# Per-entry selection of weights and destinations in the experts stage, with the matching waits on row reloads, weight reloads and result scaling

A Trainium2 kernel in raw Bass, reviewed for correctness before it was run.

## The reference

~~~python
import numpy as np
import jax
import jax.numpy as jnp
def _softmax(x, axis=-1):
    return jax.nn.softmax(x, axis=axis)
def _gelu(x):
    return jax.nn.gelu(x, approximate=True)
def _silu(x):
    return jax.nn.silu(x)
def _sigmoid(x):
    return jax.nn.sigmoid(x)
def _layernorm(x, axis=-1, eps=1e-05):
    m = jnp.mean(x, axis=axis, keepdims=True)
    v = jnp.var(x, axis=axis, keepdims=True)
    return (x - m) / jnp.sqrt(v + eps)
def _scatter_add(tgt, idx, src, axis=0):
    return tgt.at[idx].add(src)
def _segment_sum(src, seg, n):
    return jax.ops.segment_sum(src, seg, n)
kernel_name = 'mk_decoder_postln_d1_seqx_r4_b8bfa3'
def setup_inputs(seed: int=0):
    np.random.seed(seed)
    _w = jnp.asarray
    def _rec_inputs():
        import jax
        import jax.numpy as jnp
        _rk = jax.random.key(seed)
        x = 7.22e-05 + 1 * jax.random.normal(jax.random.fold_in(_rk, 1), (4, 512, 256), jnp.float32)
        _lenS = 512 - jax.random.randint(jax.random.fold_in(_rk, 7), (4,), 0, max(1, 512 // 4) + 1, jnp.int32)
        _lenS2 = 512 - jax.random.randint(jax.random.fold_in(_rk, 8), (4,), 0, max(1, 512 // 4) + 1, jnp.int32)
        _ctx_1024P = jax.random.normal(jax.random.fold_in(_rk, 11), (4, 16, 256), jnp.float32)
        _ctx_1024c = jax.random.dirichlet(jax.random.fold_in(_rk, 511), 0.3 * jnp.ones((16,), jnp.float32), (4, 512))
        _ctx_1024t = jnp.einsum('bsk,bkd->bsd', _ctx_1024c, _ctx_1024P)
        _ctx_1024t = _ctx_1024t * jax.lax.rsqrt(jnp.mean(jnp.square(_ctx_1024t)) + 1e-12) * 0.953939
        ctx_1024 = -0.000514642 + 1.00011 * (_ctx_1024t + 0.3 * jax.random.normal(jax.random.fold_in(_rk, 611), (4, 512, 256), jnp.float32))
        return (x, ctx_1024)
    x, ctx_1024 = _rec_inputs()
    def _L0_attn_setup():
        import jax, jax.numpy as jnp
        import numpy as np
        D_MODEL = 256
        NUM_HEADS = 16
        HEAD_DIM = D_MODEL // NUM_HEADS
        key = jax.random.key(seed)
        ks = jax.random.split(key, 5)
        B, S = (1, 1024)
        scale = 0.02
        return {'x': jax.random.normal(ks[0], (B, S, D_MODEL), dtype=jnp.float32), 'w_q': jax.random.normal(ks[1], (D_MODEL, D_MODEL), dtype=jnp.float32) * scale, 'w_k': jax.random.normal(ks[2], (D_MODEL, D_MODEL), dtype=jnp.float32) * scale, 'w_v': jax.random.normal(ks[3], (D_MODEL, D_MODEL), dtype=jnp.float32) * scale, 'w_o': jax.random.normal(ks[4], (D_MODEL, D_MODEL), dtype=jnp.float32) * scale}
    _L0_attn_all = _L0_attn_setup()
    _L0_attn_in = {k: v for k, v in _L0_attn_all.items() if k in ('w_q', 'w_k', 'w_v', 'w_o')}
    del _L0_attn_all
    def _L0_xattn_setup():
        import jax, jax.numpy as jnp
        import numpy as np
        B, L_ENC, L_DEC, D = (16, 128, 128, 256)
        key = jax.random.key(seed)
        k1, k2, k3, k4, k5, k6 = jax.random.split(key, 6)
        encoder_hc = jax.random.normal(k1, (B, L_ENC, D), dtype=jnp.float32)
        decoder_hq = jax.random.normal(k2, (B, L_DEC, D), dtype=jnp.float32)
        w_sim = jax.random.normal(k3, (3 * D,), dtype=jnp.float32) * 0.02
        b_sim = jax.random.normal(k4, (1,), dtype=jnp.float32) * 0.02
        W_qv = jax.random.normal(k5, (4 * D, D), dtype=jnp.float32) * 0.02
        b_qv = jax.random.normal(k6, (D,), dtype=jnp.float32) * 0.02
        return {'encoder_hc': encoder_hc, 'decoder_hq': decoder_hq, 'w_sim': w_sim, 'b_sim': b_sim, 'W_qv': W_qv, 'b_qv': b_qv}
    _L0_xattn_all = _L0_xattn_setup()
    _L0_xattn_in = {k: v for k, v in _L0_xattn_all.items() if k in ('w_sim', 'b_sim', 'W_qv', 'b_qv')}
    del _L0_xattn_all
    def _L0_ffn_setup():
        import jax, jax.numpy as jnp
        import numpy as np
        NUM_EXPERTS = 160
        TOP_K = 8
        ROUTED_SCALE = 2.5
        HIDDEN = 256
        INTER = 128
        key = jax.random.key(seed)
        ks = jax.random.split(key, 7)
        B, S = (1, 512)
        return {'hidden_states': jax.random.normal(ks[0], (B, S, HIDDEN), dtype=jnp.float32), 'router_w': jax.random.normal(ks[1], (NUM_EXPERTS, HIDDEN), dtype=jnp.float32) * 0.02, 'expert_bias': jnp.zeros((NUM_EXPERTS,), dtype=jnp.float32), 'w_gate': jax.random.normal(ks[2], (NUM_EXPERTS, INTER, HIDDEN), dtype=jnp.float32) * 0.02, 'w_down': jax.random.normal(ks[3], (NUM_EXPERTS, HIDDEN, INTER), dtype=jnp.float32) * 0.02, 'w_gate_shared': jax.random.normal(ks[4], (INTER, HIDDEN), dtype=jnp.float32) * 0.02, 'w_down_shared': jax.random.normal(ks[5], (HIDDEN, INTER), dtype=jnp.float32) * 0.02}
    _L0_ffn_all = _L0_ffn_setup()
    _L0_ffn_in = {k: v for k, v in _L0_ffn_all.items() if k in ('router_w', 'expert_bias', 'w_gate', 'w_down', 'w_gate_shared', 'w_down_shared')}
    del _L0_ffn_all
    return {'x': x, 'ctx_1024': ctx_1024, 'L0_attn_w_q': _L0_attn_in['w_q'], 'L0_attn_w_k': _L0_attn_in['w_k'], 'L0_attn_w_v': _L0_attn_in['w_v'], 'L0_attn_w_o': _L0_attn_in['w_o'], 'L0_xattn_w_sim': _L0_xattn_in['w_sim'], 'L0_xattn_b_sim': _L0_xattn_in['b_sim'], 'L0_xattn_W_qv': _L0_xattn_in['W_qv'], 'L0_xattn_b_qv': _L0_xattn_in['b_qv'], 'L0_ffn_router_w': _L0_ffn_in['router_w'], 'L0_ffn_expert_bias': _L0_ffn_in['expert_bias'], 'L0_ffn_w_gate': _L0_ffn_in['w_gate'], 'L0_ffn_w_down': _L0_ffn_in['w_down'], 'L0_ffn_w_gate_shared': _L0_ffn_in['w_gate_shared'], 'L0_ffn_w_down_shared': _L0_ffn_in['w_down_shared']}
def reference(x, ctx_1024, L0_attn_w_q, L0_attn_w_k, L0_attn_w_v, L0_attn_w_o, L0_xattn_w_sim, L0_xattn_b_sim, L0_xattn_W_qv, L0_xattn_b_qv, L0_ffn_router_w, L0_ffn_expert_bias, L0_ffn_w_gate, L0_ffn_w_down, L0_ffn_w_gate_shared, L0_ffn_w_down_shared):
    import jax
    import jax.numpy as jnp
    def _L0_attn_ref(x, w_q, w_k, w_v, w_o):
        import jax, jax.numpy as jnp
        import numpy as np
        D_MODEL = 256
        NUM_HEADS = 16
        HEAD_DIM = D_MODEL // NUM_HEADS
        B, S, _ = x.shape
        q = x @ w_q.T
        k = x @ w_k.T
        v = x @ w_v.T
        q = q.reshape(B, S, NUM_HEADS, HEAD_DIM)
        k = k.reshape(B, S, NUM_HEADS, HEAD_DIM)
        v = v.reshape(B, S, NUM_HEADS, HEAD_DIM)
        scale = HEAD_DIM ** (-0.5)
        scores = jnp.einsum('bqhd,bkhd->bhqk', q, k) * scale
        weights = jax.nn.softmax(scores, axis=-1)
        out = jnp.einsum('bhqk,bkhd->bqhd', weights, v)
        concat = out.reshape(B, S, D_MODEL)
        return concat @ w_o.T
    def _L0_xattn_ref(encoder_hc, decoder_hq, w_sim, b_sim, W_qv, b_qv):
        import jax, jax.numpy as jnp
        import numpy as np
        B, L_ENC, L_DEC, D = (16, 128, 128, 256)
        d = encoder_hc.shape[-1]
        w1, w2, w3 = (w_sim[:d], w_sim[d:2 * d], w_sim[2 * d:])
        Sim = (encoder_hc @ w1)[:, :, None] + (decoder_hq @ w2)[:, None, :] + jnp.einsum('bid,bjd->bij', encoder_hc * w3, decoder_hq) + b_sim[0]
        A = jax.nn.softmax(Sim, axis=2)
        hq_hat = jnp.einsum('bij,bjd->bid', A, decoder_hq)
        Batt = jax.nn.softmax(jnp.max(Sim, axis=2), axis=1)
        hc_bar = jnp.einsum('bi,bid->bd', Batt, encoder_hc)[:, None, :]
        hc_hat = jnp.broadcast_to(hc_bar, encoder_hc.shape)
        feats = jnp.concatenate([encoder_hc, hq_hat, encoder_hc * hq_hat, encoder_hc * hc_hat], axis=-1)
        hcq = feats @ W_qv + b_qv
        return hcq
    def _L0_ffn_ref(hidden_states, router_w, expert_bias, w_gate, w_down, w_gate_shared, w_down_shared):
        import jax, jax.numpy as jnp
        import numpy as np
        NUM_EXPERTS = 160
        TOP_K = 8
        ROUTED_SCALE = 2.5
        HIDDEN = 256
        INTER = 128
        B, S, H = hidden_states.shape
        x = hidden_states.reshape(-1, H)
        T = x.shape[0]
        logits = x @ router_w.T + expert_bias[None, :]
        probs = jax.nn.sigmoid(logits)
        top_w, top_idx = jax.lax.top_k(probs, TOP_K)
        top_w = top_w / (jnp.sum(top_w, axis=-1, keepdims=True) + 1e-09)
        top_w = top_w * ROUTED_SCALE
        combine = jnp.zeros((T, NUM_EXPERTS), dtype=x.dtype)
        combine = combine.at[jnp.arange(T)[:, None], top_idx].set(top_w)
        h1 = jax.nn.silu(jnp.einsum('th,eih->eti', x, w_gate))
        h1w = h1 * combine.T[:, :, None]
        routed = jnp.einsum('eti,ehi->th', h1w, w_down)
        shared = jax.nn.silu(x @ w_gate_shared.T) @ w_down_shared.T
        return (routed + shared).reshape(B, S, H)
    x = _layernorm(x + _L0_attn_ref(x, L0_attn_w_q, L0_attn_w_k, L0_attn_w_v, L0_attn_w_o), axis=-1)
    x = _layernorm(x + _L0_xattn_ref(x, ctx_1024, L0_xattn_w_sim, L0_xattn_b_sim, L0_xattn_W_qv, L0_xattn_b_qv), axis=-1)
    x = _layernorm(x + _L0_ffn_ref(x, L0_ffn_router_w, L0_ffn_expert_bias, L0_ffn_w_gate, L0_ffn_w_down, L0_ffn_w_gate_shared, L0_ffn_w_down_shared), axis=-1)
    return x
_drawn_inputs = setup_inputs
def setup_inputs(seed=0):
    import zlib
    import numpy as np
    out = dict(_drawn_inputs(seed))
    spreads = {'L0_ffn_expert_bias': (0.0, 0.335)}
    factors = {'L0_attn_w_q': 8.0,
     'L0_attn_w_k': 8.0,
     'L0_attn_w_v': 8.0,
     'L0_attn_w_o': 8.0,
     'L0_xattn_b_qv': 2.835}
    for name, (base, spread) in spreads.items():
        noise = np.random.default_rng([zlib.crc32(name.encode()), seed]).standard_normal(out[name].shape)
        drawn = base * np.exp(spread * noise) if base else spread * noise
        out[name] = jnp.asarray(drawn.astype(out[name].dtype))
    for name, factor in factors.items():
        out[name] = (out[name] * factor).astype(out[name].dtype)
    return out
~~~

## The kernel before

This version passed the check below.

Parts that the change does not touch are left out, as marked.

~~~python
from contextlib import ExitStack
import concourse.bass as bass
from concourse import mybir
F32 = mybir.dt.float32
F32R = mybir.dt.float32r
BF16 = mybir.dt.bfloat16
I32 = mybir.dt.int32
U32 = mybir.dt.uint32
ALU = mybir.AluOpType
ACT = mybir.ActivationFunctionType
AX = mybir.AxisListType.X
P = 128
B, S, D = 4, 512, 256
DC = D // P
TT = S // P
HEADS, DH = 16, 16
HG = 4
NG = HEADS // HG
STEPS = B * NG
EXPERTS, TOP_K, INTER = 160, 8, 128
TOKENS = B * S
ROUTED_SCALE = 2.5
UNIT = P
UNITS = TOKENS * TOP_K // (P + 1) + 1
LATER = EXPERTS * P
POOL_ROWS = LATER + UNITS * UNIT
FILLS = 32
FILL_ROWS = POOL_ROWS // (FILLS * P)
assert FILLS * FILL_ROWS * P == POOL_ROWS
CODES = D + TOP_K
NAMES = CODES + TOP_K
ROW = NAMES + TOP_K
FAR = float(1 << 17)
BIG = float(1 << 20)
PAIRS, TWINS, ONES = 4, 3, 3
SHORTS, SHORT = 2 * TWINS, P // 2
KINDS = "tpopt" + "opopt"
RING_E = PAIRS + TWINS + ONES
WEIGHTS_E = PAIRS + SHORTS + ONES
PAGES_E = 2 * PAIRS + TWINS + ONES
assert (PAIRS, TWINS, ONES) == tuple(KINDS.count(own) for own in "pto")
HALVES = 2
ENTRIES_OF = (range(0, 5), range(5, RING_E))
PAIRS_IN, TWINS_IN, ONES_IN = (tuple(KINDS[own.start:own.stop].count(kind) for own in ENTRIES_OF) for kind in "pto")
WEIGHTS_IN, PAGES_IN = (tuple(p * PAIRS_IN[h] + t * TWINS_IN[h] + ONES_IN[h] for h in range(HALVES)) for p, t in ((1, 2), (2, 1)))
LOADS_IN = tuple(PAGES_IN[h] + TWINS_IN[h] for h in range(HALVES))
WEIGHTS_OF, PAGES_OF = (tuple(slice(sum(own[:h]), sum(own[:h + 1])) for h in range(HALVES)) for own in (WEIGHTS_IN, PAGES_IN))
PAGES = EXPERTS + UNITS
EXPERTS_AT, PAGES_AT, LISTED = (0, 8), (16, 32), 48
assert WEIGHTS_IN[0] <= EXPERTS_AT[1] and WEIGHTS_IN[1] <= PAGES_AT[0] - EXPERTS_AT[1] and max(LOADS_IN) <= 16
TURN = 3
TURNS = 18
BODIES = 1 + TURN * TURNS
COLUMNS = 9
THIRDS, SIXTHS = 342, 171
assert PAIRS == 4 and ONES == TURN == 3 and SHORTS == 6
SHORT_BANK = 6
HALF_OF = tuple(int(j >= ENTRIES_OF[1].start) for j in range(RING_E))
# ... lines 59 to 63 left out
EXPERTS_FOR, PAGES_FOR, LOADS_FOR = (tuple(columns(j, dict(zip("pto", sizes))) for j in range(RING_E))
                                     for sizes in ((1, 2, 1), (2, 1, 1), (2, 2, 1)))
PLACE_OF = tuple(PAGES_OF[HALF_OF[j]].start + PAGES_FOR[j].start for j in range(RING_E))
WEIGHTS_FOR = tuple(range(WEIGHTS_OF[HALF_OF[j]].start + EXPERTS_FOR[j].start, WEIGHTS_OF[HALF_OF[j]].start + EXPERTS_FOR[j].stop)
                    for j in range(RING_E))
LN_EPS = 1e-5
SIMILAR = (4, 5, 2, 3)
RANKS, TOTAL = 0, 5
GATES = (3, 2, 1, 6)
SHARES = (2, 6, 0, 4)
SHARED_AFTER = (2, 4, 4, 4)
RING = 4
HALF = P // 2
def repeated(ap, at, count):
    shape = list(ap.shape)
    return ap.unsqueeze(at).broadcast_to(shape[:at] + [count] + shape[at:])
class At:
# ... lines 81 to 87 left out
    def group(self, count):
        return self.i * (self.ring // count) + self.k // count
    def uses(self):
        return self.i + (self.k // self.ring + 1)
    def within(self, count):
# ... lines 93 to 111 left out
def attend(nc, xt, wq, wk, wv, ident_d, Q, K, qd, kd, od, fill, pool, pool_filled, prefetch, first_heads):
    NE = TT * HG
    NT = 3
    TILE_PAIRS = TT * HG // 2
    NP = 4
    TURNED = 1
    BANK = [(k + (k >= 4) + (k >= 6)) % NT for k in range(NE)]
    BEFORE = [None] * 3 + [0, 2, 3, 4, 5, None, 6, 7, 8, 9, 10, 11, 12]
    UPFRONT = 2
    main = lambda u: slice(HALF * u, HALF * (u + 1))
    with ExitStack() as ctx:
        sb = lambda n, s, d=F32: ctx.enter_context(nc.sbuf_tensor(n, s, d))
        sem = lambda n: ctx.enter_context(nc.semaphore(n))
        V = sb("a_v", [P, B, TT, HEADS * 2 * DH])
        mx = sb("a_mx", [P, RING, TT, P])
        ident = sb("a_ident", [P, P])
        E = sb("a_e", [P, NE, S])
# ... lines 129 to 133 left out
        psS = ctx.enter_context(nc.psum_tensor("a_psS", [P, 2, 2, S], F32))
        psT = ctx.enter_context(nc.psum_tensor("a_psT", [P, NT, S], F32))
        psO = ctx.enter_context(nc.psum_tensor("a_psO", [P, S], F32))
# ... lines 137 to 153 left out
        LOADS = 10
        LAST = STEPS + 3
# ... lines 156 to 158 left out
        def _(sp):
            sp.dma_start(Wq, wq).then_inc(w_in[0], 16)
            sp.dma_start(xT[:, 0], xt[0]).then_inc(x_in[0], 16)
            sp.dma_start(Wk, wk).then_inc(w_in[1], 16)
            sp.dma_start(Wv, wv).then_inc(w_in[2], 16)
            for b in range(1, B):
                sp.dma_start(xT[:, b], xt[b]).then_inc(x_in[b], 16)
            sp.dma_start(ident[:], ident_d).then_inc(const_in, 16)
            def store_parts(b):
                for n in range(NP):
                    to = (qd, kd)[n // 2][2 * b + n % 2].rearrange("s e h g q -> s (e h g) q")
                    for part, (src, done) in enumerate(((hi, hi_done), (lo, lo_done))):
                        sp.wait_ge(done, NP * b + n + 1)
                        sp.dma_start(to[part], src[:, n].bitcast(F32)).then_inc(part_stored[n], 16)
            def load(at):
                if at.fixed and at.n % NG == 0 and at.n < RING + 1:
                    for n in range(NP):
                        sp.wait_ge(part_stored[n], 16 * 2 * (1 if at.n == 0 else B))
                if not at.first(RING):
                    sp.wait_ge(rescored, NE * (at.n - (RING - 1)))
# ... lines 179 to 233 left out
        def _(pe):
# ... lines 235 to 240 left out
            def project_part(b, n, bank):
                pe.wait_ge(x_in[b], 16)
                pe.wait_ge(w_in[n // 2], 16)
                for c in range(DC):
# ... lines 245 to 281 left out
            def turn_maxima(at):
# ... lines 283 to 288 left out
                for qt in range(TT):
                    last = nc.tensor.transpose(psT[:, TURNED, qt * P:(qt + 1) * P], mx[:, at.slot, qt], ident[:])
                last.then_inc(turned, 1)
            def rescore(at, k):
                m, g = at.back(-1), at.back(1)
# ... lines 294 to 329 left out
            def step(at):
# ... lines 331 to 337 left out
                if scoring:
                    pe.wait_ge(group_in[at.slot], 16 * LOADS * at.uses())
                for i in range(TILE_PAIRS):
                    if finishing:
# ... lines 342 to 363 left out
        def _(act):
# ... lines 365 to 377 left out
            def shift(at):
                act.wait_ge(turned, at.n + 1)
                nc.scalar.activation(Q[main(1), at.slot, 0::2], repeated(psT[main(1), TURNED], 1, 2), ACT.Copy,
                                     scale=-1.0).then_inc(shifted0, 1)
            def copy_values(at):
                act.wait_ge(weighed, TT * (at.n + 1))
# ... lines 384 to 386 left out
            def step(at):
# ... lines 388 to 394 left out
                for i in range(NE):
                    if finishing:
                        act.wait_ge(rescored, f.n * NE + (i + 1))
                        if not f.first() and i % HG == 0:
                            act.wait_ge(weighed, f.n * TT - (TT - 1 - i // HG))
                        nc.scalar.activation(E[:, i], psT[:, BANK[i]], ACT.Exp, scale=DH ** -0.5).then_inc(expd, 1)
                    if ending and i == 1:
                        copy_values(g)
# ... lines 403 to 408 left out
        def _(dve):
# ... lines 410 to 415 left out
            def divide(at):
# ... lines 417 to 421 left out
                dve.wait_ge(inverted, at.n + 1)
                nc.vector.tensor_tensor(On[:], o[:, :, :, 0:DH], repeated(inv[:], 3, DH), ALU.mult).then_inc(divided, 1)
            def shift(at):
                dve.wait_ge(turned, at.n + 1)
                nc.vector.tensor_scalar(Q[main(0), at.slot, 1::2], repeated(psT[main(0), TURNED], 1, 2), -1.0, None,
                                        ALU.mult).then_inc(shifted1, 1)
            def step(at):
                for i in range(TILE_PAIRS):
                    if at.first(B - UPFRONT) and i < NP:
                        split(UPFRONT + at.n, i)
                    if at.within(STEPS):
# ... lines 433 to 436 left out
                        nc.vector.tensor_reduce(mx[:, at.slot, qt, 2 * DH * pair::HALF], psS[:, pair], AX,
                                                ALU.max).then_inc(maxed, 1)
                    if at.back(1).within(STEPS) and i == (0 if at.back(2).within(STEPS) else TILE_PAIRS - 1):
                        shift(at.back(1))
# ... lines 441 to 459 left out
MAGIC = float(0x5F3759DF)
# ... lines 461 to 493 left out
CONSTS = {"ident": P, "below": P, "far": EXPERTS, "home": EXPERTS, "expert": EXPERTS, "entry": 2, "slot": TOP_K * TT}
COL = {}
for _name, _n in CONSTS.items():
    COL[_name] = slice(sum(CONSTS[k] for k in COL), sum(CONSTS[k] for k in COL) + _n)
N_CONST = sum(CONSTS.values())
class MixInputs:
    def __init__(self, nc, ctx, consts, wo, wqv, wr, w, cols, rowsb, x, ctx_t, ctx_r):
        sb = lambda n, s: ctx.enter_context(nc.sbuf_tensor(n, s, F32))
# ... lines 502 to 506 left out
        self.O, self.o_in = sb("m_o", [P, TT, D]), ctx.enter_context(nc.semaphore("m_o_in"))
        self.X, self.CT, self.CR = sb("m_x", [P, TT, D]), sb("m_ct", [P, DC, S]), sb("m_cr", [P, TT, D])
        self.const_in, self.weights_in, self.x_in, self.ct_in, self.cr_in = (
            ctx.enter_context(nc.semaphore(f"m_{n}")) for n in ("const_in", "weights_in", "x_in", "ct_in", "cr_in"))
# ... lines 511 to 515 left out
    def load(self, sp):
        consts, wo, wqv, wr, w, cols, rowsb, x, ctx_t, ctx_r = self.sources
        for dst, src in ((self.C, consts), (self.Wo, wo), (self.Cols, cols), (self.Rb, rowsb)):
            sp.dma_start(dst[:], src).then_inc(self.const_in, 16)
        sp.dma_start(self.X[:], x[0]).then_inc(self.x_in, 16)
        sp.dma_start(self.CT[:], ctx_t[0]).then_inc(self.ct_in, 16)
        sp.dma_start(self.CR[:], ctx_r[0]).then_inc(self.cr_in, 16)
        for dst, src in ((self.Wqv, wqv), (self.Wr, wr), (self.Ws, w[EXPERTS])):
            sp.dma_start(dst[:], src).then_inc(self.weights_in, 16)
def mix(nc, inputs, x, ctx_t, ctx_r, od, rows, place, dispatch, last_sent, tables, w, pool, pool_filled, spent):
    with ExitStack() as ctx:
        sb = lambda n, s, d=F32: ctx.enter_context(nc.sbuf_tensor(n, s, d))
        sem = lambda n: ctx.enter_context(nc.semaphore(n))
        C, Wo, Wqv, Wr, Ws, Cols, Rb = (
            inputs.C, inputs.Wo, inputs.Wqv, inputs.Wr, inputs.Ws, inputs.Cols, inputs.Rb)
        X, CT, CR = inputs.X, inputs.CT, inputs.CR
# ... lines 532 to 536 left out
        OT = sb("m_ot", [P, DC, S])
# ... lines 538 to 540 left out
        A, AT = sb("m_a", [P, TT, S]), sb("m_at", [P, TT, S])
        GS, XS = A, inputs.tokens()
# ... lines 543 to 574 left out
        ps = ctx.enter_context(nc.psum_tensor("m_ps", [P, 8, S], F32))
# ... lines 576 to 597 left out
        def _(sp):
            def load_a(b):
                sp.wait_ge(o_turned, b)
                inputs.load_heads(sp, od[b])
                sp.wait_ge(projected, TT * b)
                sp.dma_start(X[:], x[b]).then_inc(x_in, 16)
            def load_b(b):
                sp.wait_ge(similar, TT * b)
# ... lines 606 to 618 left out
            for r in range(2):
                sp.wait_ge(sent[r], (B - r) // 2 * (16 * TT * TOP_K))
            sp.wait_ge(shared_added, B)
            sp.wait_ge(last_sent, 16 * TT * TOP_K)
            for j in ENTRIES_OF[0]:
                tables.load_rows(sp, pool, j, first_pages)
        @block.gpsimd
        def _(pool_eng):
# ... lines 627 to 650 left out
            for r in range(2):
                pool_eng.wait_ge(sent[r], (B - r) // 2 * (16 * TT * TOP_K))
        @block.tensor
        def _(pe):
# ... lines 655 to 668 left out
            def project_heads(b):
                pe.wait_ge(ot_done, b + 1)
                pe.wait_ge(x_in, b * 16 + 16)
                h = two(2)
                for t in range(TT):
# ... lines 674 to 807 left out
        def _(act):
# ... lines 809 to 828 left out
            def step(n, part_b, part_c, part_a):
                tile = lambda t: n * TT + (t + 1)
                if part_b:
# ... lines 832 to 835 left out
                    def scale_row(i):
                        act.wait_ge(row_inverted, tile(i))
                        nc.scalar.activation(A[:, i], A[:, i], ACT.Copy, scale=rinv[:, i:i + 1]).then_inc(row_scaled, 1)
                    def copy_row(i):
                        act.wait_ge(row_turned, tile(i))
# ... lines 841 to 881 left out
        def _(dve):
            dve.wait_ge(const_in, 16 * 4)
            dve.wait_ge(ones_set, 3)
            nc.vector.tensor_copy(slots[:], C[:, COL["slot"]].rearrange("p (t k) -> p t k", t=TT)).then_inc(state_set, 1)
            for state in (count[:], held[:], last_shift[:]):
                nc.vector.memset(state, 0.0).then_inc(state_set, 1)
# ... lines 888 to 909 left out
            def step(n, part_b, part_c, part_a):
# ... lines 911 to 1116 left out
                def fill_tables():
# ... lines 1118 to 1124 left out
                    for h in range(HALVES):
# ... lines 1126 to 1145 left out
                        for i in range(2):
                            do(nc.vector.tensor_scalar(names[:, :, :, i], in_pairs(0)[:, :, pairs_to_here:pairs_to_here + pairs_here],
                                                       -1.0, float(EXPERTS), ALU.mult, ALU.add))
                        twin_at = slice(first + 2 * pairs_here, first + 2 * pairs_here + twins_here)
                        for i in range(2):
                            where = slice(SHORT * i, SHORT * (i + 1))
                            do(nc.vector.tensor_scalar(tables.expert[where, 0:shorts_full, twin_at],
                                                       short(0)[where, :, shorts_own.start + i:shorts_own.stop:2],
                                                       -1.0, float(EXPERTS), ALU.mult, ALU.add))
                        do(nc.vector.tensor_scalar(tables.expert[:, 0:full, twin_at.stop:PAGES_OF[h].stop],
                                                   alone(0)[:, :, ones_to_here:ones_to_here + ones_here],
                                                   -1.0, float(EXPERTS), ALU.mult, ALU.add))
# ... lines 1158 to 1160 left out
                def row_max(i):
                    dve.wait_ge(similar, tile(i))
                    nc.vector.tensor_reduce(nmax[:, i:i + 1], ps[:, SIMILAR[i]], AX, ALU.max, negate=True).then_inc(row_maxed, 1)
                def invert_row(i):
                    dve.wait_ge(row_expd, tile(i))
# ... lines 1166 to 1180 left out
                if part_b:
# ... lines 1182 to 1187 left out
                    sync1()
                    nc.vector.tensor_reduce(um[:], u[:], AX, ALU.max).then_inc(um_done, 1)
                    invert_row(3)
                if part_c:
                    name()
                if part_b:
                    dve.wait_ge(um_turned, n + 1)
                    nc.vector.tensor_reduce(g[:], ps[0:1, 4, 0:P], AX, ALU.max).then_inc(g_done, 1)
                if part_c:
                    count_rows()
# ... lines 1198 to 1203 left out
                if part_b:
                    dve.wait_ge(hc_summed, n + 1)
                    do1(nc.vector.tensor_reduce(esum[:], ps[:, 4, 2 * P:2 * P + TT], AX, ALU.add))
                    sync1()
                    do1(nc.vector.reciprocal(einv[:], esum[:]))
# ... lines 1209 to 1216 left out
                if part_c:
                    places()
                    dve.sem_inc(rows_done, 1)
                if part_b:
                    for c in range(DC):
# ... lines 1222 to 1226 left out
                if part_b:
                    statistics(nc, o1, two(4), st, mv, v, y[:, TT:], shift[:, TT:], t4[:],
                               lambda t: dve.wait_ge(mixed, tile(t | 1)))
                    dve.sem_inc(measured2, 1)
                if part_a:
                    measure_heads(n + 1)
                if part_b:
                    logits()
                if part_a:
                    use_x1(n + 1)
                if part_c and not part_b:
                    add_shared(0)
                    list_entries()
                    for b in range(1, B):
                        add_shared(b)
                    fill_tables()
                    dve.sem_inc(tables_done, 1)
            run(dve, start, step)
class Tables:
    def __init__(self, nc, ctx, X):
        self.nc, self.X = nc, X
        sb = lambda n, s, d: ctx.enter_context(nc.sbuf_tensor(n, s, d))
        self.entry = sb("t_entry", [P, BODIES, LISTED], I32)
        self.expert = sb("t_expert", [P, BODIES, PAGES_E], I32)
        self.more = sb("t_more", [P, 1], I32)
        self.W = sb("e_w", [P, WEIGHTS_E, DC * INTER + D], F32)
        self.w_in, self.x_in = ([ctx.enter_context(nc.semaphore(f"e_{n}_in{r}")) for r in range(RING_E)] for n in "wx")
# ... lines 1254 to 1258 left out
    def pages_of(self, i, h, engine):
        return self.nc.values_load_multi_w_load_instructions(
            self.entry[0:1, bass.ds(i, 1), PAGES_AT[h]:PAGES_AT[h] + LOADS_IN[h]].rearrange("a h e -> a (h e)"),
            engines=[engine], min_val=0, max_val=PAGES - 1,
            skip_runtime_bounds_check_because="every entry is the number of a page")[1]
    def load_weights(self, eng, w, slot, experts):
        for place, column in zip(WEIGHTS_FOR[slot], EXPERTS_FOR[slot]):
            eng.dma_start(self.W[:, place], w[bass.ds(experts[column], 1)].rearrange("a p n -> (a p) n")).then_inc(self.w_in[slot], 16)
    def load_rows(self, sp, pool, slot, pages):
        pairs, loads, place, here = PAIRS_IN[HALF_OF[slot]], LOADS_FOR[slot], PLACE_OF[slot], self.x_in[slot]
        if KINDS[slot] == "p":
            for k in range(2):
                number = pages[k * pairs + loads.start // 2]
                sp.dma_start(self.X[:, place + k], pool[bass.ds(number * P, P)]).then_inc(here, 16)
        elif KINDS[slot] == "t":
            for k in range(2):
                number = pages[loads.start + k]
                sp.dma_start(self.X[SHORT * k:SHORT * (k + 1), place], pool[bass.ds(number * P, SHORT)]).then_inc(here, 16)
        else:
            sp.dma_start(self.X[:, place], pool[bass.ds(pages[loads.start] * P, P)]).then_inc(here, 16)
def experts(nc, tokens, tables, w, pool, contrib):
    ORDERED = 5
    GATE_LAG, DOWN_LAG = 2, 4
    RESULTS = TURN
    AHEAD = RING_E - DOWN_LAG
    pages_of, weights_of = [len(own) for own in PAGES_FOR], [len(own) for own in WEIGHTS_FOR]
    loads_of = [len(own) for own in LOADS_FOR]
    pages_before = [sum(pages_of[:j]) for j in range(RING_E)]
    body = lambda at: at.i + at.k // RING_E
    half = lambda at: HALF_OF[at.slot]
    at_half = lambda at: body(at) * HALVES + half(at)
    at_entry = lambda at: at.slot - ENTRIES_OF[half(at)].start
    pages = lambda at: pages_of[at.slot]
    page = lambda at: PLACE_OF[at.slot]
    ring_of = lambda at: at.k // RING_E % RESULTS * PAGES_E
    result = lambda at: ring_of(at) + page(at)
    pages_done = lambda at: body(at) * PAGES_E + pages_before[at.slot]
    pages_in = PAGES_IN
    ALL = BODIES * RING_E
    def before(banks):
        bank = lambda j: j % RING_E % banks
        return [next(d for d in range(1, RING_E + 1) if bank(j - d) == bank(j)) for j in range(RING_E)]
    XT_RING = 5
    X_BANKS, G_BANKS, Y_BANKS = 4, 2, 2
    x_back, g_back, y_back, xt_back = (before(n) for n in (X_BANKS, G_BANKS, Y_BANKS, XT_RING))
    with ExitStack() as ctx:
        sb = lambda n, s, d=F32: ctx.enter_context(nc.sbuf_tensor(n, s, d))
        sem = lambda n: ctx.enter_context(nc.semaphore(n))
        ident = tokens.ident
        W, w_in = tables.W, tables.w_in
        X, Y = tables.X, tokens.C[:].rearrange("p r t k d -> p (r t k) d")
        weight, dest = sb("e_weight", [P, RESULTS * PAGES_E]), sb("e_dest", [P, RESULTS * PAGES_E], U32)
        same, chosen_w, chosen_d = (sb(f"e_{n}", [P, max(pages_in), TOP_K]) for n in ("same", "chosen_w", "chosen_d"))
        slot = sb("e_slot", [P, max(pages_in)])
        XT, G = sb("e_xt", [P, XT_RING, DC * 2 * P]), sb("e_g", [P, XT_RING, 2 * P])
        psX, psG, psY = (ctx.enter_context(nc.psum_tensor(f"e_ps{n}", [P, banks, S], F32))
                         for n, banks in (("x", X_BANKS), ("g", G_BANKS), ("y", Y_BANKS)))
        ps_x = lambda at, a, b: psX[:, at.slot % X_BANKS, a:b]
        ps_g = lambda at, n: psG[:, at.slot % G_BANKS, 0:n]
        ps_y = lambda at, k: psY[:, at.slot % Y_BANKS, k * D:(k + 1) * D]
        x_in = tables.x_in
        sent, freed = ([sem(f"e_{n}{h}") for h in range(HALVES)] for n in ("sent", "freed"))
        picked, turned, xt_done, gated, silu_done, downed, y_done = (
            sem(f"e_{n}") for n in ("picked", "turned", "xt_done", "gated", "silu_done", "downed", "y_done"))
        picking, sending, w_loading, x_loading = (sem(f"e_{n}") for n in ("picking", "sending", "w_loading", "x_loading"))
        def run(eng, step, drain, ahead=0):
            more = eng.value_load(tables.more[0:1, 0:1], min_val=0, max_val=TURNS)
            first = RING_E - ahead
            for k in range(first):
                step(At(0, k, RING_E))
            with eng.Fori(0, TURNS) as i:
                with eng.If(i < more):
                    for k in range(first, first + TURN * RING_E):
                        step(At(i * TURN, k, RING_E))
            for k in range(first, RING_E + drain):
                step(Past(more * TURN, k, RING_E))
            return more * TURN
        block = ctx.enter_context(nc.Block(no_gpsimd_drain=True))
        @block.sync
        def _(sp):
            listed = {}
            def step(at):
                h, j = half(at), at_entry(at)
                if j == 0 and not (h == 0 and at.first(RING_E)):
                    listed[0] = tables.pages_of(body(at), h, mybir.EngineType.SP)
                if at.first(RING_E):
                    if h > 0:
                        tables.load_rows(sp, pool, at.slot, listed[0])
                    return
                sp.wait_ge(turned, at.n - (RING_E - 1))
                sp.sem_inc(x_loading, 1)
                if j == 0:
                    sp.wait_ge(picked, at_half(at) - (HALVES - 1))
                    sp.sem_inc(x_loading, 1)
                tables.load_rows(sp, pool, at.slot, listed[0])
            more = run(sp, step, 0)
            for h in range(HALVES):
                sp.wait_ge(sent[h], more * (16 * pages_in[h]) + 16 * pages_in[h])
            for n in range(tokens.RING * TT):
                tokens.load(sp, n)
        @block.tensor
        def _(pe):
            def step(at):
                if at.within(ALL):
                    pe.wait_ge(x_in[at.slot], 16 * loads_of[at.slot] * at.uses())
                    if not at.first(x_back[at.slot]):
                        pe.wait_ge(xt_done, at.n - (x_back[at.slot] - 1))
                    n = pages(at)
                    for c in range(DC):
                        for k in range(n):
                            last = nc.tensor.transpose(ps_x(at, (c * n + k) * P, (c * n + k + 1) * P),
                                                       X[:, page(at) + k, c * P:(c + 1) * P], ident)
                    last.then_inc(turned, 1)
                f = at.back(GATE_LAG)
                if f.within(ALL):
                    pe.wait_ge(w_in[f.slot], 16 * weights_of[f.slot] * f.uses())
                    pe.wait_ge(xt_done, f.n + 1)
                    if not f.first(g_back[f.slot]):
                        pe.wait_ge(silu_done, f.n - (g_back[f.slot] - 1))
                    n = pages(f) * P
                    own = n // weights_of[f.slot]
                    for k, place in enumerate(WEIGHTS_FOR[f.slot]):
# ... lines 1381 to 1385 left out
                f = at.back(DOWN_LAG)
                if f.within(ALL):
                    pe.wait_ge(silu_done, f.n + 1)
                    if not f.first(y_back[f.slot]):
                        pe.wait_ge(y_done, pages_done(f.back(y_back[f.slot] - 1)))
                    for k in range(pages(f)):
                        high = P // weights_of[f.slot]
                        for i, place in enumerate(WEIGHTS_FOR[f.slot]):
                            last = nc.tensor.matmul(ps_y(f, k)[i * high:(i + 1) * high],
                                                    G[:, f.slot % XT_RING, k * P + i * high:k * P + (i + 1) * high],
                                                    W[:, place, DC * INTER:], start=True, stop=True)
                    last.then_inc(downed, 1)
            run(pe, step, DOWN_LAG)
        @block.vector
        def _(dve):
            def pick(at, part):
                h, hn = half(at), at_half(at)
                slots, n = PAGES_OF[h], pages_in[h]
                of_pages = tables.expert[:, bass.ds(body(at), 1), slots].rearrange("p h s -> p (h s)")
                if part == 0:
                    for r in ENTRIES_OF[h]:
                        dve.wait_ge(x_in[r], 16 * loads_of[r] * at.uses())
                    nc.vector.tensor_tensor(same[:, 0:n], X[:, slots, NAMES:ROW].bitcast(I32),
                                            repeated(of_pages, 2, TOP_K),
                                            ALU.is_equal).then_inc(picking, 1)
                if part == 1:
                    dve.wait_ge(picking, hn * ORDERED + 1)
                    nc.vector.tensor_tensor(chosen_w[:, 0:n], X[:, slots, D:CODES], same[:, 0:n], ALU.mult).then_inc(picking, 1)
                    nc.vector.tensor_tensor(chosen_d[:, 0:n], X[:, slots, CODES:NAMES], same[:, 0:n],
                                            ALU.mult).then_inc(picking, 1)
                if part == 2:
                    dve.wait_ge(picking, hn * ORDERED + 3)
                    if not at.first(RING_E):
                        dve.wait_ge(freed[h], at.uses() - 1)
                    results = slice(ring_of(at) + slots.start, ring_of(at) + slots.stop)
                    nc.vector.tensor_reduce(weight[:, results], chosen_w[:, 0:n], AX, ALU.add).then_inc(picking, 1)
                    nc.vector.tensor_reduce(slot[:, 0:n], chosen_d[:, 0:n], AX, ALU.add).then_inc(picking, 1)
                    dve.wait_ge(picking, hn * ORDERED + 5)
                    nc.vector.tensor_scalar(dest[:, results], slot[:, 0:n], BIG, None, ALU.add).then_inc(picked, 1)
            def step(at):
                if at.first():
                    for h in range(HALVES):
                        dve.sem_inc(freed[h], RESULTS - 1)
                dve.wait_ge(turned, at.n + 1)
                if not at.first(xt_back[at.slot]):
                    dve.wait_ge(gated, at.n - (xt_back[at.slot] - 1))
                n = pages(at) * DC * P
                nc.vector.tensor_copy(XT[:, at.slot % XT_RING, 0:n], ps_x(at, 0, n)).then_inc(xt_done, 1)
                if 1 <= at_entry(at) < 4:
                    pick(at, at_entry(at) - 1)
            run(dve, step, 0)
        @block.scalar
        def _(act):
            numbers = {}
            def load(n):
                if at_entry(n) == 0:
                    numbers[0] = tables.experts_of(body(n), half(n), mybir.EngineType.Activation)
                act.wait_ge(downed, n.n - (RING_E - 1))
                act.sem_inc(w_loading, 1)
                tables.load_weights(act, w, n.slot, numbers[0])
            def step(at):
                f = at.back(GATE_LAG)
                if f.within(ALL):
                    act.wait_ge(gated, f.n + 1)
                    n = pages(f) * P
                    nc.scalar.activation(G[:, f.slot % XT_RING, 0:n], ps_g(f, n), ACT.Silu).then_inc(silu_done, 1)
                f = at.back(DOWN_LAG)
                if f.within(ALL):
                    act.wait_ge(downed, f.n + 1)
                    if at_entry(f) == 0:
                        act.wait_ge(picked, at_half(f) + 1)
                    for k in range(pages(f)):
                        nc.scalar.activation(Y[:, result(f) + k], ps_y(f, k), ACT.Copy,
                                             scale=weight[:, result(f) + k:result(f) + k + 1]).then_inc(y_done, 1)
                if not (at.fixed or isinstance(at, Past)):
                    load(at.back(-AHEAD))
            run(act, step, DOWN_LAG, AHEAD)
        @block.gpsimd
        def _(pool_eng):
            def step(at):
                f = at.back(DOWN_LAG)
                if f.within(ALL):
                    if at_entry(f) == 0 and not f.first(RING_E):
                        pool_eng.wait_ge(sent[half(f)], 16 * pages_in[half(f)] * (f.uses() - 1))
                        pool_eng.sem_inc(freed[half(f)], 1)
                    for k in range(pages(f)):
                        pool_eng.wait_ge(y_done, pages_done(f) + (k + 1))
                        pool_eng.sem_inc(sending, 1)
                        nc.gpsimd.indirect_dma_start(
                            out=contrib, out_offset=bass.IndirectOffsetOnAxis(
                                ap=dest[:, result(f) + k:result(f) + k + 1], axis=0),
                            in_=Y[:, result(f) + k], in_offset=None, bounds_check=TOKENS * TOP_K - 1,
                            oob_is_err=False).then_inc(sent[half(f)], 16)
            more = run(pool_eng, step, DOWN_LAG)
            for h in range(HALVES):
                pool_eng.wait_ge(sent[h], more * (16 * pages_in[h]) + 16 * pages_in[h])
class Tokens:
    RING = 2
    def __init__(self, nc, ctx, inputs, contrib):
        self.ident, self.X, self.contrib = inputs.C[:, COL["ident"]], inputs.tokens(), contrib
        self.C = ctx.enter_context(nc.sbuf_tensor("c_c", [P, self.RING, TT, TOP_K, D], F32))
        self.c_in = [ctx.enter_context(nc.semaphore(f"c_c_in{r}")) for r in range(self.RING * TT)]
    def load(self, sp, n):
        slot, rows = n % (self.RING * TT), self.contrib[n * P * TOP_K:(n + 1) * P * TOP_K]
        sp.dma_start(self.C[:, slot // TT, slot % TT], rows.rearrange("(p k) d -> p k d", k=TOP_K)).then_inc(self.c_in[slot], 16)
def combine(nc, tokens, out):
    RING = tokens.RING
    BY_PE = 4
    with ExitStack() as ctx:
        sb = lambda n, s, d=F32: ctx.enter_context(nc.sbuf_tensor(n, s, d))
        sem = lambda n: ctx.enter_context(nc.semaphore(n))
        Cn, c_in = tokens.C, tokens.c_in
        X, ident = tokens.X, tokens.ident
        H, Y = sb("c_h", [P, RING, TT, D]), sb("c_y", [P, RING, TT, D])
# ... lines 1500 to 1502 left out
        ps = ctx.enter_context(nc.psum_tensor("c_ps", [P, RING * TT, S], F32))
# ... lines 1504 to 1510 left out
        def _(sp):
            for n in range(RING * TT, B * TT):
# ... lines 1513 to 1515 left out
                tokens.load(sp, n)
            half = slice(TT // 2, TT)
            sp.wait_ge(finished, TT // 2)
            sp.dma_start(out[B - 1].rearrange("(t p) d -> p t d", p=P)[:, half],
                         Y[:, (B - 1) % RING, half]).then_inc(ended, 16)
            sp.wait_ge(ended, 16)
        @block.tensor
# ... lines 1523 to 1535 left out
        def _(act):
            for b in range(B):
                r = b % RING
                act.wait_ge(measured, b + 1)
                if b >= RING:
                    act.wait_ge(stored[r], 16 * (b // RING))
                own = range(TT if b < B - 1 else TT // 2)
                for t in own:
                    nc.scalar.activation(Y[:, r, t], H[:, r, t], ACT.Identity, scale=y[:, r, t:t + 1],
                                         bias=shift[:, r, t:t + 1]).then_inc(normed, 1)
                act.wait_ge(normed, TT * b + own.stop)
# ... lines 1547 to 1551 left out
        def _(dve):
            o = Order(dve, ordered)
            for b in range(B):
# ... lines 1555 to 1573 left out
                scale_and_shift(nc, o, st, mv, v, y[:, r], shift[:, r], t4[:])
                dve.sem_inc(measured, 1)
            r = (B - 1) % RING
            dve.wait_ge(stored[r], 16 * (B // RING - 1))
# ... lines 1578 to 1580 left out
def decoder_layer(nc, xt, x, ctx_t, ctx_r, wq, wk, wv, wo, wqv, wr, cols, rowsb, w, consts, out):
    dram = lambda n, s, d=F32: nc.dram_tensor(n, s, d, kind="Internal").ap()
    qd, kd = (dram(n, [STEPS // 2, 2, DH, HG, 2, S]) for n in ("q_parts", "k_parts"))
    od = dram("o_heads", [B, P, TT, D])
    pool = dram("row_pool", [POOL_ROWS, ROW])
    contrib = dram("contributions", [TOKENS * TOP_K, D])
    with ExitStack() as ctx:
        pool_filled = ctx.enter_context(nc.semaphore("pool_filled"))
        inputs = MixInputs(nc, ctx, consts, wo, wqv, wr, w, cols, rowsb, x, ctx_t, ctx_r)
        with ExitStack() as heads:
            Q, K = (heads.enter_context(nc.sbuf_tensor(n, [P, RING, HG, S], F32R)) for n in ("a_q", "a_k"))
            fill = heads.enter_context(nc.sbuf_tensor("fill", [P, FILL_ROWS * ROW], F32))
            spent = attend(nc, xt, wq, wk, wv, consts[:, COL["ident"]], Q, K, qd, kd, od, fill, pool, pool_filled,
                           inputs.load, lambda sp: inputs.load_heads(sp, od[0]))
        X = ctx.enter_context(nc.sbuf_tensor("rows", [P, max(PAGES_E, B * TT), ROW], F32))
        rows = X[:, 0:B * TT].rearrange("p (b t) r -> p b t r", b=B)
        last_sent = ctx.enter_context(nc.semaphore("last_sent"))
        place = ctx.enter_context(nc.sbuf_tensor("places", [P, B, TT, TOP_K], U32))
        tables = Tables(nc, ctx, X)
        def dispatch(b, sent, tiles):
            for t in tiles:
                for k in range(TOP_K):
                    nc.gpsimd.indirect_dma_start(
                        out=pool, out_offset=bass.IndirectOffsetOnAxis(ap=place[:, b, t, k:k + 1], axis=0),
# ... lines 1605 to 1623 left out
def kernel(**inputs):
# ... lines 1625 to 1627 left out
    I = {k: np.asarray(v) for k, v in inputs.items()}
# ... lines 1629 to 1652 left out
    args = [nc.dram_tensor(k, v.shape, mybir.dt.from_np(v.dtype), kind="ExternalInput").ap() for k, v in arrays.items()]
    out = nc.dram_tensor("out", (B, S, D), F32, kind="ExternalOutput").ap()
# ... lines 1655 to 1657 left out
~~~

## The change

The vector engine used to pick each row's weight and destination once per half ring, spread over three steps. It now picks for each ring entry right after that entry's `XT` copy, multiplying and reducing weights and codes together in `chosen` and `found`. Row reloads then need a single wait on `picked`. The scalar engine waits for picks twice per half, and the weight load relies on the `downed` wait already made in the same step.

~~~diff
--- before.py
+++ after.py
@@ -1276,9 +1276,9 @@
                 sp.dma_start(self.X[SHORT * k:SHORT * (k + 1), place], pool[bass.ds(number * P, SHORT)]).then_inc(here, 16)
         else:
             sp.dma_start(self.X[:, place], pool[bass.ds(pages[loads.start] * P, P)]).then_inc(here, 16)
 def experts(nc, tokens, tables, w, pool, contrib):
-    ORDERED = 5
+    ORDERED = 3
     GATE_LAG, DOWN_LAG = 2, 4
     RESULTS = TURN
     AHEAD = RING_E - DOWN_LAG
     pages_of, weights_of = [len(own) for own in PAGES_FOR], [len(own) for own in WEIGHTS_FOR]
@@ -1306,11 +1306,10 @@
         sem = lambda n: ctx.enter_context(nc.semaphore(n))
         ident = tokens.ident
         W, w_in = tables.W, tables.w_in
         X, Y = tables.X, tokens.C[:].rearrange("p r t k d -> p (r t k) d")
-        weight, dest = sb("e_weight", [P, RESULTS * PAGES_E]), sb("e_dest", [P, RESULTS * PAGES_E], U32)
-        same, chosen_w, chosen_d = (sb(f"e_{n}", [P, max(pages_in), TOP_K]) for n in ("same", "chosen_w", "chosen_d"))
-        slot = sb("e_slot", [P, max(pages_in)])
+        found, dest = sb("e_found", [P, RESULTS * PAGES_E, 2]), sb("e_dest", [P, RESULTS * PAGES_E], U32)
+        same, chosen = sb("e_same", [P, 2, TOP_K]), sb("e_chosen", [P, 2, 2, TOP_K])
         XT, G = sb("e_xt", [P, XT_RING, DC * 2 * P]), sb("e_g", [P, XT_RING, 2 * P])
         psX, psG, psY = (ctx.enter_context(nc.psum_tensor(f"e_ps{n}", [P, banks, S], F32))
                          for n, banks in (("x", X_BANKS), ("g", G_BANKS), ("y", Y_BANKS)))
         ps_x = lambda at, a, b: psX[:, at.slot % X_BANKS, a:b]
@@ -1344,13 +1343,10 @@
                 if at.first(RING_E):
                     if h > 0:
                         tables.load_rows(sp, pool, at.slot, listed[0])
                     return
-                sp.wait_ge(turned, at.n - (RING_E - 1))
+                sp.wait_ge(picked, at.n - (RING_E - 1))
                 sp.sem_inc(x_loading, 1)
-                if j == 0:
-                    sp.wait_ge(picked, at_half(at) - (HALVES - 1))
-                    sp.sem_inc(x_loading, 1)
                 tables.load_rows(sp, pool, at.slot, listed[0])
             more = run(sp, step, 0)
             for h in range(HALVES):
                 sp.wait_ge(sent[h], more * (16 * pages_in[h]) + 16 * pages_in[h])
@@ -1397,32 +1393,26 @@
                     last.then_inc(downed, 1)
             run(pe, step, DOWN_LAG)
         @block.vector
         def _(dve):
-            def pick(at, part):
-                h, hn = half(at), at_half(at)
-                slots, n = PAGES_OF[h], pages_in[h]
+            def pick(at):
+                slots = slice(page(at), page(at) + pages(at))
+                dve.wait_ge(x_in[at.slot], 16 * loads_of[at.slot] * at.uses())
                 of_pages = tables.expert[:, bass.ds(body(at), 1), slots].rearrange("p h s -> p (h s)")
-                if part == 0:
-                    for r in ENTRIES_OF[h]:
-                        dve.wait_ge(x_in[r], 16 * loads_of[r] * at.uses())
-                    nc.vector.tensor_tensor(same[:, 0:n], X[:, slots, NAMES:ROW].bitcast(I32),
-                                            repeated(of_pages, 2, TOP_K),
-                                            ALU.is_equal).then_inc(picking, 1)
-                if part == 1:
-                    dve.wait_ge(picking, hn * ORDERED + 1)
-                    nc.vector.tensor_tensor(chosen_w[:, 0:n], X[:, slots, D:CODES], same[:, 0:n], ALU.mult).then_inc(picking, 1)
-                    nc.vector.tensor_tensor(chosen_d[:, 0:n], X[:, slots, CODES:NAMES], same[:, 0:n],
-                                            ALU.mult).then_inc(picking, 1)
-                if part == 2:
-                    dve.wait_ge(picking, hn * ORDERED + 3)
-                    if not at.first(RING_E):
-                        dve.wait_ge(freed[h], at.uses() - 1)
-                    results = slice(ring_of(at) + slots.start, ring_of(at) + slots.stop)
-                    nc.vector.tensor_reduce(weight[:, results], chosen_w[:, 0:n], AX, ALU.add).then_inc(picking, 1)
-                    nc.vector.tensor_reduce(slot[:, 0:n], chosen_d[:, 0:n], AX, ALU.add).then_inc(picking, 1)
-                    dve.wait_ge(picking, hn * ORDERED + 5)
-                    nc.vector.tensor_scalar(dest[:, results], slot[:, 0:n], BIG, None, ALU.add).then_inc(picked, 1)
+                if not at.first(RING_E) and at_entry(at) == 0:
+                    dve.wait_ge(freed[half(at)], at.uses() - 1)
+                n = pages(at)
+                nc.vector.tensor_tensor(same[:, 0:n], X[:, slots, NAMES:ROW].bitcast(I32), repeated(of_pages, 2, TOP_K),
+                                        ALU.is_equal).then_inc(picking, 1)
+                dve.wait_ge(picking, at.n * ORDERED + 1)
+                both = chosen[:, 0:n]
+                nc.vector.tensor_tensor(both, X[:, slots, D:NAMES].rearrange("p s (c k) -> p s c k", k=TOP_K),
+                                        repeated(same[:, 0:n], 2, 2), ALU.mult).then_inc(picking, 1)
+                dve.wait_ge(picking, at.n * ORDERED + 2)
+                results = slice(result(at), result(at) + n)
+                nc.vector.tensor_reduce(found[:, results], both, AX, ALU.add).then_inc(picking, 1)
+                dve.wait_ge(picking, at.n * ORDERED + 3)
+                nc.vector.tensor_scalar(dest[:, results], found[:, results, 1], BIG, None, ALU.add).then_inc(picked, 1)
             def step(at):
                 if at.first():
                     for h in range(HALVES):
                         dve.sem_inc(freed[h], RESULTS - 1)
@@ -1430,19 +1420,16 @@
                 if not at.first(xt_back[at.slot]):
                     dve.wait_ge(gated, at.n - (xt_back[at.slot] - 1))
                 n = pages(at) * DC * P
                 nc.vector.tensor_copy(XT[:, at.slot % XT_RING, 0:n], ps_x(at, 0, n)).then_inc(xt_done, 1)
-                if 1 <= at_entry(at) < 4:
-                    pick(at, at_entry(at) - 1)
+                pick(at)
             run(dve, step, 0)
         @block.scalar
         def _(act):
             numbers = {}
             def load(n):
                 if at_entry(n) == 0:
                     numbers[0] = tables.experts_of(body(n), half(n), mybir.EngineType.Activation)
-                act.wait_ge(downed, n.n - (RING_E - 1))
-                act.sem_inc(w_loading, 1)
                 tables.load_weights(act, w, n.slot, numbers[0])
             def step(at):
                 f = at.back(GATE_LAG)
                 if f.within(ALL):
@@ -1451,13 +1438,13 @@
                     nc.scalar.activation(G[:, f.slot % XT_RING, 0:n], ps_g(f, n), ACT.Silu).then_inc(silu_done, 1)
                 f = at.back(DOWN_LAG)
                 if f.within(ALL):
                     act.wait_ge(downed, f.n + 1)
-                    if at_entry(f) == 0:
-                        act.wait_ge(picked, at_half(f) + 1)
+                    if at_entry(f) in (0, 2):
+                        act.wait_ge(picked, f.n + (2 if at_entry(f) == 0 else 3))
                     for k in range(pages(f)):
                         nc.scalar.activation(Y[:, result(f) + k], ps_y(f, k), ACT.Copy,
-                                             scale=weight[:, result(f) + k:result(f) + k + 1]).then_inc(y_done, 1)
+                                             scale=found[:, result(f) + k, 0:1]).then_inc(y_done, 1)
                 if not (at.fixed or isinstance(at, Past)):
                     load(at.back(-AHEAD))
             run(act, step, DOWN_LAG, AHEAD)
         @block.gpsimd
~~~

## The check

The check is the build for the chip, then a run in the instruction-level simulator with its race detector on. The run must end, and the outputs must be finite and agree with the reference within bounds. The ways it can end:

A. it passes
B. a data race: two accesses to the same memory (SBUF, PSUM or DRAM) that nothing orders, a PSUM bank conflict among them
C. a semaphore race: a wait that different increments can meet, or an increment or clear that is not ordered with a wait and can change what the wait sees
D. deadlock or hang: instructions wait on each other for ever, whether the build finds the cycle, the simulator stops, or the run times out
E. NaN or inf turns up in an output or on the way
F. wrong values: finite, but they differ from the reference by more than the check allows
G. a read of memory that was never written or still holds another tile's data, or an access out of bounds
H. the build refuses the kernel: no space, an operand or instruction that the hardware rules do not allow, or a check of the builder such as low-precision accumulation
I. the chip stops the program with an error

## The review, before the run

**Weight reload on the scalar queue (least trusted).** `load` drops `act.wait_ge(downed, n.n - (RING_E - 1))` and the `w_loading` increment.
- The call is `load(at.back(-AHEAD))` with AHEAD = 10 - 4 = 6, so n.n - 9 = at.n - 3.
- The same step has already executed `act.wait_ge(downed, f.n + 1)` with f.n = at.n - 4, which is the same value.
- Loads run only in loop steps, k = 4..33, where `f` is always a real entry, so no load lacks that wait. Entry n - 10's down matmuls have therefore finished reading `W`.
- The remaining doubt is whether a wait followed by an ACTIVATE also holds the sequencer for a later DMA. If the wait rides on the ACTIVATE, the DMA could start early. As a separate instruction in the queue, it holds everything behind it.

**Row buffer `X`.** Readers are the transposes and picking's compare and multiply; the writer is SP's reload.
- SP waits `picked >= at.n - 9`, meaning entry at.n - 10 is picked.
- DVE waits `turned, at.n + 1` before picking, so `picked` covers the transposes too.
- Both DVE reads of `X` are closed by waits on `picking` before the `picked` increment.
- The next `x_in` increments follow both PE's and DVE's waits on the previous use.

**`picking` counts.** There are three increments per entry (`same`, `both`, `found`) and ORDERED = 3. The waits at 3n+1, 3n+2 and 3n+3 match. Together they also close reuse of `same` and `chosen` by the next entry.

**`found` to scalar.** After entry n, `picked` is n+1.
- At entry 0 of a half the wait is f.n+2, covering entries 0 and 1.
- At entry 2 it is f.n+3, covering entries 2, 3 and 4.
- Both halves have five entries, so all are covered, and the last wait of a run equals the total number of picks.

**`dest` to the scatter.** Pool waits for `y_done`, which the scalar engine raises after seeing the covering `picked`. This is ordered.

**Result ring.** Body b overwrites body b-3. `freed` starts at 2, and Pool's increment in body m follows all sends of bodies up to m-1. DVE's wait for b therefore needs the increment of body b-2, which proves bodies up to b-3 are sent. The sends imply `y_done`, so reads of `found` are over. Waiting at entry 0 protects the whole half.

**Deadlock.** Scalar step a waits at most for the pick of entry a-2.
- That pick needs transposes a-2, an old `gated`, `x_in`, and `freed` from about two bodies back.
- PE step a-3 needs scalar work up to entry a-7 for SiLU, a-9 for evacuation and the weight load of entry a-5, all done earlier. There is no cycle.
- SP depends only on picks ten entries back.

**Shapes.**
- `D:NAMES` is 16 columns, weights then codes, so `(c k)` with k = 8 gives [P,n,2,8].
- `repeated(same[:, 0:n], 2, 2)` gives the same shape, and the reduce writes [P,n,2].
- An entry has at most two pages, so the buffers of two fit.
- Three free dimensions are already used by `On` in `attend`.
- `found[:, result(f) + k, 0:1]` is [P,1] fp32, and column 1 feeds `dest` as the code did before.

**Indices.** `page(at)` and `result(at)` are the places the reloads and evacuation already use. `expert` and `X` share the page column as before. Body is at most 54 of 55.

**Numerics, space and PSUM.** The products and 8-term sums are unchanged. SBUF use falls. PSUM banks and their waits are untouched. Nothing shown still names `weight`, `slot` or `chosen_w`.

Chances: A 70%, B 14%, C 3%, D 4%, E 1%, F 3%, G 1%, H 3%, I 1%.

Forecast: A

## The result

The version passed the check. It also gave the right result on a Trainium2 chip.

## Which parts matter

Each of these was run through the same check:

- the change without its part at lines 1348 to 1352 (from `sp.wait_ge(turned, at.n - (RING_E - 1))`) of the kernel before: failed with a data race ("RaceCondition: Single-core race (core 0) / WRITE(rows) without proper synchronization with prior op READ(rows) which is DVE instruction #807, but this WRITE is only synchronized with DVE instructions through #805. The current op is SDMA packets on HWDGE queue of SP (qSPDynamicHW) engines 0,1,2,3,4,5,6,7,8,9,10,11,12,13,14,15 (#303 on engine 0). / Prior Instruction I-7535 : DVE TensorTensor wait:S[e_x_in1]>=32 out=[dt.float32@e_same_set:[[16, 128], [1, 16]]] in=[dt.int32@rows_set+272:[[4480, 128], [280, 2], [1, 8]], dt.int32@t_expert_set:[[770, 128], [1, ")

## Why

**Row reloads on SP.** This is the one place decided by a run. The compare and the multiply of an entry read `X[:, slots, NAMES:ROW]` and `X[:, slots, D:NAMES]`, and SP overwrites the same pages for the entry ten later.

The new `sp.wait_ge(picked, at.n - (RING_E - 1))` asks for `at.n` - 9 picks, so entry `at.n` - 10 has finished. DVE runs `dve.wait_ge(turned, at.n + 1)` before `pick(at)`, so the same count also covers PE's transposes.

With this part left out, the old waits meet a `picked` that now counts entries instead of halves. For entry 10 the old wait is `at_half(at)` - 1 = 2 - 1 = 1, which now means entry 0 only. For entry 11 the old wait is `turned` >= 2, which says nothing about DVE's compare of entry 1.

The tool's report fits this. The unprotected read waits on `S[e_x_in1]>=32`: slot 1 is a pair with two loads, and 16 · 2 · 1 = 32 is its first use, so the reader is entry 1's compare. The message says SP is ordered with DVE only through #805, while that compare is #807. The first reload of slot 1 is entry 11's, which fits as the writer, though the message does not name its entry.

**Counts on `picking`.** Each entry adds three: compare, multiply, reduce. `ORDERED = 3` matches, with waits at 3n+1, 3n+2 and 3n+3. They order each result before its reader on the same engine. They also make the small `same` and `chosen` safe to reuse, since entry n has read both before entry n+1 writes them. Keeping 5 would have asked for 6 at entry 1, when only 4 increments could have happened, and DVE would have stopped (not run).

**Weight and destination to their readers.** The scalar engine waits at places 0 and 2 of each half. The count `f.n + 2` at place 0 covers places 0 and 1; `f.n + 3` at place 2 covers places 2, 3 and 4. Both halves hold five entries, so nothing is left over. The scatter reads `dest` only after `y_done`, which comes after those waits. One less on the second wait would drop place 4 from that count (not run).

**Reuse of `found` and `dest`.** Three bodies share the ring. `freed` starts at 2 and body b waits for b, so it needs Pool's increment in body b-2. Pool makes that only after all sends of bodies up to b-3. The wait now stands at place 0, before the half's first pick, so one wait covers the half.

**Weight reloads.** The dropped wait asked for `downed` >= `n.n` - 9. With `AHEAD` = 6 the load made at step `at` is for `at.n` + 6, so that is `at.n` - 3. The same step has already executed `act.wait_ge(downed, f.n + 1)` with `f.n` = `at.n` - 4, which is the same number. A larger `DOWN_LAG` with `AHEAD` held at 6, or a load moved above that wait, would break the equality (not run).

**What is not settled.** Only the SP part was left out in a run. The `downed`, `freed` and scalar `picked` arguments rest on the code, and on the pass of the whole change with the race detector on. Nothing shown says why `w_loading` was incremented before each weight load, or whether the change makes the kernel faster.

## On a chip

This version also gave the right result on a Trainium2 chip. Timings and inputs which that run did not meet stay open, among them whether the `downed` wait in front of an ACTIVATE holds the weight reload's DMA in every case. The Trainium skill's VectorE page says a same-engine read after a write can return stale data on silicon without a semaphore; the `picking` waits in the code cover the picking chain.

## The review in hindsight

The forecast was right. The deciding step was on the row buffer: "DVE waits `turned, at.n + 1` before picking, so `picked` covers the transposes too", together with the count `at.n` - 9. The left-out run confirms that this wait is needed: with the old waits nothing orders SP's overwrite after DVE's compare.

The review put its least trust in the weight reload, with a doubt about whether a wait in front of an ACTIVATE also holds a later DMA. Its arithmetic there (`at.n` - 3 on both sides) was correct, and the pass with the race detector on is consistent with the wait holding the queue. No run isolates that point, and the tool message prints DVE's `x_in` wait on the TensorTensor itself, so a wait in this build can ride on the instruction after it.

The review did not work out what the old SP waits would have meant under the new unit of `picked`. That comparison, 1 half against 1 entry at entry 10, shows from the code alone why the wait had to change. This is an omission of emphasis; the conclusion was sound.

## What to carry to other kernels

When a change makes a semaphore count a finer event, recompute every wait on it in the new unit. Here, with SP's waits left in the old unit, nothing ordered a row reload after the vector engine's read of the same rows, and the race detector reported it.

When a buffer has two reading engines, check that the waits before its refill cover both readers. A wait on the first reader alone (`turned`) did not cover the second.
